# A change to a kernel

A Trainium2 kernel in raw Bass. Each change is traced through the code before it is run; then its result is given, and at the end why.

## The inputs

From the reference program:

~~~python
kernel_name = 'mk_early_fusion_d1_tok_img768_r4_66c0dc'
~~~

The reference program's inputs, by name, type and shape:

~~~text
x: float32 [16, 3, 128, 128]
txt: float32 [16, 32, 192]
L0_tok_conv_w: float32 [192, 3, 16, 16]
L0_tok_conv_b: float32 [192]
L0_tok_wq: float32 [192, 192]
L0_tok_bq: float32 [192]
L0_tok_wk: float32 [192, 192]
L0_tok_bk: float32 [192]
L0_tok_wv: float32 [192, 192]
L0_tok_bv: float32 [192]
L0_tok_wo: float32 [192, 192]
L0_tok_bo: float32 [192]
L0_attn_W_in: float32 [192, 768]
L0_attn_conv_w: float32 [4, 1, 384]
L0_attn_conv_b: float32 [384]
L0_attn_W_x: float32 [384, 80]
L0_attn_W_dt: float32 [48, 384]
L0_attn_b_dt: float32 [384]
L0_attn_A_log: float32 [384, 16]
L0_attn_D_param: float32 [384]
L0_attn_W_out: float32 [384, 192]
L0_ffn_w_in: float32 [1024, 192]
L0_ffn_g_in: float32 [192]
L0_ffn_w_out: float32 [192, 512]
L0_ffn_g_out: float32 [512]
~~~

## The kernel

This version passes the check below. Parts that the changes do not touch are left out, as marked.

~~~python
from contextlib import ExitStack
import math
import concourse.bass as bass
from concourse import mybir
F32 = mybir.dt.float32
BF16 = mybir.dt.bfloat16
ALU = mybir.AluOpType
ACT = mybir.ActivationFunctionType
AX = mybir.AxisListType
NB, NP, NT = 16, 64, 32
L = NP + NT
D = 192
F = 96
# ... lines 14 to 18 left out
DI, CT = 384, 3
# ... lines 20 to 29 left out
QB = 4
QT = QB * L
NTL = QT // 128
NQ = NB // QB
PAIR = 2
BLOCK = NS // PAIR
QSTEPS = 3 * BLOCK
STEPS = NQ * QSTEPS
LAST = NQ - 1
# ... lines 39 to 46 left out
MIXER = dict(stats=-32, root=-31, xn=-30, turn=-29, turned=-28, xi0=-28, xi1=-27, xi2=-27, tap0=-27, tap1=-26, tap2=-26,
             cv0=-26, cv1=-25, cv2=-21, tu0=-25, tu1=-24, tu2=-20, us0=-24, us1=-23, us2=-19, x=-18, x_out=-17,
             dt0=-16, dt1=-16, dt2=-16, sp=-15, times_u=-13, later0=-14, later1=-12, later2=-9, edges=-6,
             z0=-14, z1=-13, z2=-13, tz0=-13, tz1=-12, tz2=-12, zs0=-12, zs1=-11, zs2=-11)
FFN = dict(yg0=-15, yg1=-7, yg2=1, out0=2, out1=3, add0=4, add1=5, spread=6, root_in=7, center=7, gain_in=8, max_in=10,
           scale_in=11, quant_in=12, q1=13, q1_out=14, mean_square=24, scale_out=26, quant_out0=27, quant_out1=28,
           q2a=28, q2b=29, q2_out0=29, q2_out1=30, f2a=30, f2b=31, finish0=31, finish1=32)
FFN.update(silu=15)
for i in range(NTL):
    FFN.update({"gate%d" % i: 14, "up%d" % i: 16 + i // 2, "times%d" % i: 17 + i // 2, "square%d" % i: 18 + i // 2,
                "gain%d" % i: 19 + i // 2, "max%d" % i: 21 + i // 2})
AT = {(name, q): QSTEPS * q + r for q in range(1, NQ) for name, r in MIXER.items()}
AT.update({(name, q): QSTEPS * (q + 1) + r for q in range(NQ) for name, r in FFN.items()})
AT.update({("finish0", NQ - 2): STEPS + 12, ("finish1", NQ - 2): STEPS + 13})
AT.update({("q2b", NQ - 1): STEPS + 28, ("q2a", NQ - 1): STEPS + 29, ("f2b", NQ - 1): STEPS + 30, ("f2a", NQ - 1): STEPS + 31,
           ("finish1", NQ - 1): STEPS + 31, ("finish0", NQ - 1): STEPS + 32})
for i in range(NTL):
    AT.update({("gate%d" % i, NQ - 1): STEPS + 14 + i, ("up%d" % i, NQ - 1): STEPS + 14 + i})
AT.update({("out_part", LAST): STEPS - 4})
FIRST_MIXER = dict(stats=0, root=1, xn=2, turn=2, turned=3, xi0=3, xi1=4, xi2=4, tap0=4, tap1=5, tap2=5,
                   cv0=5, cv1=6, cv2=10, tu0=6, tu1=7, tu2=11, us0=7, us1=9, us2=12, x=13, x_out=14, dt0=15, dt1=15, dt2=15, sp=16,
                   times_u=18, later0=17, later1=18, later2=19, edges=21, z0=11, z1=12, z2=12, tz0=12, tz1=13, tz2=13,
                   zs0=13, zs1=14, zs2=15)
AT.update({(name, 1): g for name, g in FIRST_MIXER.items()})
AT.update({("later1", 0): 2, ("times_u1", 0): 3, ("edges1", 0): 4,
           ("later2", 0): 7, ("times_u2", 0): 8, ("edges2", 0): 9})
AT.update({(name, 0): g for name, g in dict(z0=0, z1=0, z2=0, tz0=1, tz1=1, tz2=1, zs0=1, zs1=2, zs2=2).items()})
FIRST_STEP, LAST_STEP = 0, STEPS + 33
# ... lines 75 to 81 stand in the diff
PE_JOBS = (("turn", (("turn", 0), ("turn", 1))), ("xi0", (("xi", 0),)), ("xi1", (("xi", 1),)), ("xi2", (("xi", 2),)),
           ("z0", (("z", 0),)), ("z1", (("z", 1),)), ("z2", (("z", 2),)), ("x", (("x", 0),)),
           ("cv0", (("cv", 0),)), ("cv1", (("cv", 1),)), ("cv2", (("cv", 2),)),
           ("dt0", (("dt", 0),)), ("dt1", (("dt", 1),)), ("dt2", (("dt", 2),)), ("out0", (("out", 0),)), ("out1", (("out", 1),)),
           ("out_part", (("out", 0), ("out", 1))),
           ("q1", (("q1", 0), ("q1", 1))),
           ("gate0", (("gate", 0),)), ("gate1", (("gate", 1),)), ("gate2", (("gate", 2),)),
           ("up0", (("up", 0),)), ("up1", (("up", 1),)), ("up2", (("up", 2),)),
           ("q2a", (("q2", 0), ("q2", 1))), ("q2b", (("q2", 2),)), ("f2a", (("f2", 0),)), ("f2b", (("f2", 1),)))
LAST_READ = {"turn0": "turned", "turn1": "turned", "x0": "x_out", "q10": "q1_out", "q11": "q1_out",
             "q20": "q2_out0", "q21": "q2_out0", "q22": "q2_out1", "f20": "finish0", "f21": "finish1"}
for i in range(NTL):
    LAST_READ.update({"xi%d" % i: "tap%d" % i, "cv%d" % i: "us%d" % i, "z%d" % i: "zs%d" % i, "dt%d" % i: "sp", "out%d" % i: "add%d" % i,
                      "gate%d" % i: "silu", "up%d" % i: "times%d" % i})
JOBS = [("turn", 0, 0), ("turn", 0, 1), ("xi", 0, 0), ("xi", 0, 1), ("xi", 0, 2), ("x", 0, 0), ("dt", 0, 0), ("dt", 0, 1), ("dt", 0, 2)]
# ... lines 97 to 101 left out
WIDE_FROM = JOBS.index(("q2", NQ - 2, 0))
ORDINAL = {key: sum(k[0] == key[0] for k in JOBS[:i + 1]) for i, key in enumerate(JOBS)}
def banks_of_jobs():
    last, of, before = {}, {}, {}
    for i, key in enumerate(JOBS):
        open_ = range(6, 8) if i < FRONT_JOBS else range(5, 8) if i < WIDE_FROM else range(1, 8)
        left = AT.get((LAST_READ["%s%d" % (key[0], key[2])], key[1]), FIRST_STEP - FRONT_JOBS + i)
        of[key] = min(open_, key=lambda k: last.get(k, (FIRST_STEP - 99, k)))
        before[key] = last[of[key]][2] if of[key] in last else None
        last[of[key]] = (left, i, key)
    return of, before
BANK_OF, BEFORE = banks_of_jobs()
def early_fusion(nc, x_cols, txt, cw, vec96, wq, wk, wv, wo, bo, vec128, w_in, w_xd, w_xbc, w_dt, w_out,
                 f_in, f_out, g_in, g_out, cst, out):
    bc_dram = nc.dram_tensor("bc_rows", (NQ, NS, 2, QT), F32).ap()
    with ExitStack() as ctx:
# ... lines 118 to 120 left out
        def sem(name):
            if name not in sems:
                sems[name] = ctx.enter_context(nc.semaphore(name))
            return sems[name]
        CST = sb("cst_sb", [128, 134])
        ident, headmask = CST[:, 0:128], CST[0:F, 128:134]
# ... lines 127 to 142 left out
        w_out_sb = sb("w_out_sb", [128, CT, D])
        f_in_q = sb("f_in_q", [F, 2, 2 * FH], BF16)
        f_out_q = sb("f_out_q", [128, 4, D], BF16)
        g_in_bc = sb("g_in_bc", [128, D])
# ... lines 147 to 156 left out
        h = sb("h", [128, NQ * NTL, D])
# ... lines 158 to 161 left out
        REST = MIX + STEP + NTL * D + 3 * QT
# ... lines 163 to 175 left out
        u, delta, later, du, sres = ([None, None] for _ in range(5))
        for s in range(2):
            u[s], delta[s], later[s], du[s], sres[s] = (tile3() for _ in range(5))
# ... lines 179 to 181 left out
        xn = carve(NTL * D).rearrange("p (i c) -> p i c", i=NTL)
# ... lines 183 to 188 left out
        cw_sb = early[:, 10240:10240 + KT * D].rearrange("p (k n) -> p k n", k=KT)
# ... lines 190 to 197 left out
        ao = carve(2 * D).rearrange("p (s c) -> p s c", s=2)
# ... lines 199 to 201 left out
        wA = carve(4 * 2 * D, F).rearrange("p (w m n) -> p w m n", w=4, m=2)
        wq_sb, wk_sb, wv_sb, wo_sb = (wA[:, i] for i in range(4))
        xq = carve(NTL * D, at=REST).rearrange("p (i c) -> p i c", i=NTL)
# ... lines 205 to 207 left out
        st = carve(NQ * 20 * NTL).rearrange("p (s k i) -> p s k i", s=NQ, k=20)
        dst = carve(NTL * 6).rearrange("p (i c) -> p i c", i=NTL)
        dmv = carve(NQ * NTL * 2).rearrange("p (s i c) -> p s i c", s=NQ, i=NTL)
# ... lines 211 to 213 left out
        def tiles(q, i=slice(0, NTL)):
            return h[:, NTL * q:NTL * (q + 1)][:, i]
        def part(slots, q, m=slice(0, CT)):
            return slots[q % 2][:, m]
        PS = ctx.enter_context(nc.psum_tensor("PS", [128, 8 * 512], F32))
        def bank(i, n=1):
# ... lines 220 to 238 left out
        project_out = bank(5)[:, 0:2 * D]
        def job_bank(*key):
            return bank(BANK_OF[key])
        def job_here(engine, kind, q, i):
            engine.wait_ge(sem("job_" + kind), ORDINAL[kind, q, i])
        def job_left(engine, kind, q, i):
            engine.wait_ge(sem("left_" + kind), ORDINAL[kind, q, i])
# ... lines 246 to 260 left out
        def _(sp):
            def load(name, dst, src):
                sp.dma_start(dst, src).then_inc(sem("ld_" + name), 16)
# ... lines 264 to 278 left out
            for i, rows, n in ((0, 0, 64), (0, 96, 32), (1, 0, 32), (1, 64, 64), (2, 32, 64)):
                load("txt", parts[rows:rows + n, :, i, :], bo.unsqueeze(0).unsqueeze(0).broadcast_to([n, NQ, D]))
# ... lines 281 to 287 left out
            load("mix", w_out_sb[:, :, :], w_out)
            load("g", g_in_bc[:, :], g_in.partition_broadcast(128))
            load("g", g_out_bc[:, :], g_out.partition_broadcast(128))
            def store(q, j):
                sp.wait_ge(sem("left_f2"), ORDINAL["f2", q, j])
                t = slice(2, 3) if j else slice(0, 2)
                sp.dma_start(out[QB * q:QB * (q + 1)].rearrange("b l d -> (b l) d").rearrange("(i p) d -> p i d", p=128)[:, t],
                             tiles(q, t)).then_inc(sem("out_stored"), 16)
# ... lines 296 to 306 left out
            for q in range(NQ):
# ... lines 308 to 311 left out
            store(NQ - 2, 0)
            store(NQ - 2, 1)
            store(NQ - 1, 1)
            store(NQ - 1, 0)
            sp.wait_ge(sem("out_stored"), 32 * NQ)
        @block.gpsimd
        def _(pool):
# ... lines 319 to 342 left out
            def root(q):
                pool.wait_ge(sem("var_b"), q + 1)
                link(P.tensor_scalar(rstd[:, :], bmv[:, :, 1], 1.0, LN_EPS, ALU.mult, ALU.add))
                link(P.tensor_tensor(rstd[:, :], rstd[:, :], minus_half[:, :], ALU.pow))
                link(P.tensor_tensor(nmr[:, :], bmv[:, :, 0], rstd[:, :], ALU.mult))
                P.tensor_scalar(nmr[:, :], nmr[:, :], -1.0, 0.0, ALU.mult, ALU.add).then_inc(sem("norm_b"), 1)
            def times_u(q, m=slice(0, CT)):
                job_left(pool, "dt", q, m if q == 0 else CT - 1)
                P.tensor_tensor(part(du, q, m), part(delta, q, m), part(u, q, m), ALU.mult).then_inc(sem("du_ready"), 1)
            def edges(q, m):
# ... lines 353 to 355 left out
                P.tensor_tensor(part(delta, q, m).rearrange("p (b l) -> p b l", b=QB)[:, :, 0], ones[:, 0:QB],
                                edge[:, m:m + 1].broadcast_to([128, QB]), ALU.mult).then_inc(sem("edges_in"), 1)
            def times_b(g):
# ... lines 359 to 365 left out
                P.tensor_tensor(pair(vR[:, g % VRING]), part(du, q, m).unsqueeze(1).broadcast_to([128, PAIR, QT]),
# ... lines 367 to 371 left out
            def root_in(q):
                S = st[:, q]
                pool.wait_ge(sem("var_ready"), q + 1)
                link(P.tensor_scalar(S[:, 2], dmv[:, q, :, 1], 1.0 + RMS_EPS, RMS_EPS * LN_EPS, ALU.mult, ALU.add))
                ins = P.tensor_tensor(S[:, 2], S[:, 2], minus_half[:, :], ALU.pow)
                if q == LAST:
# ... lines 378 to 380 left out
            def center(q):
                if q:
                    job_here(pool, "q1", q - 1, 1)
                P.tensor_tensor(xq, tiles(q), dmv[:, q, :, 0:1].broadcast_to([128, NTL, D]),
                                ALU.subtract).then_inc(sem("centered"), 1)
            def gain_in(q):
                pool.wait_ge(sem("ld_g"), 16 * LOADS["g"])
                pool.wait_ge(sem("centered"), q + 1)
                P.tensor_tensor(xq, xq, g_in_bc[:, :].unsqueeze(1).broadcast_to([128, NTL, D]), ALU.mult
                                ).then_inc(sem("xg_ready"), 1)
            def scale_in(q):
# ... lines 392 to 397 left out
                P.tensor_scalar(S[:, 6], S[:, 6], 127.0, 0.0, ALU.mult, ALU.add).then_inc(sem("q1_scale"), 1)
# ... lines 399 to 402 left out
            def mean_square(q):
# ... lines 404 to 408 left out
                link(P.tensor_scalar(S[:, 11], S[:, 11], 1.0 / FH, RMS_EPS, ALU.mult, ALU.add))
                link(P.tensor_tensor(S[:, 11], S[:, 11], minus_half[:, :], ALU.pow))
                ins = P.tensor_tensor(S[:, 12], S[:, 11], S[:, 8], ALU.mult)
                if q == LAST:
# ... lines 413 to 415 left out
            def scale_out(q):
# ... lines 417 to 421 left out
                link(P.tensor_scalar(S[:, 15], S[:, 14], 127.0, 0.0, ALU.mult, ALU.add))
# ... lines 423 to 425 left out
            def beside(g):
# ... lines 427 to 440 left out
                for q in due("center", g):
                    if q < LAST:
                        center(q)
                for q in due("gain_in", g):
                    if q < LAST:
                        gain_in(q)
                for q in due("scale_in", g):
                    if q < LAST:
                        scale_in(q)
                for b in range(NTL):
                    for q in due("gain%d" % b, g):
                        if q < LAST:
# ... lines 453 to 455 left out
                for q in due("scale_out", g):
                    if q < LAST:
# ... lines 458 to 469 left out
            for g in range(LAST_STEP):
                if g + 2 < STEPS:
                    times_b(g + 2)
                beside(g)
                if g < STEPS and not on_vector(g):
                    times_c(g)
        @block.tensor
        def _(pe):
            def mm(o_, l_, r_, start, stop):
                return pe.matmul(o_, l_, r_, start=start, stop=stop)
            pe.wait_ge(sem("ld_cw"), 16 * LOADS["cw"])
            for hf in range(2):
                if hf:
                    pe.wait_ge(sem("ld_x1"), 16)
                for m in range(2):
                    for k in range(KT):
                        if hf == 0 and m == 0 and k % 2 == 0:
                            pe.wait_ge(sem("ld_x0_%d" % k), 16)
                        ins = mm(bank(2 * hf + m)[0:F, :], cw_sb[:, k, F * m:F * (m + 1)], xs[hf][:, k, :],
# ... lines 489 to 491 left out
            mm(bank(7)[:, 0:2], ones[:, :], wsum[:, :], True, True).then_inc(sem("wsum_ps"), 1)
            pe.wait_ge(sem("ld_qkv"), 16 * LOADS["qkv"])
            at = 4
            for hf in range(2):
                pe.wait_ge(sem("qkv_sb"), 2 * hf + 2)
                for w in (wq_sb, wk_sb):
                    for m in range(2):
# ... lines 499 to 502 left out
                        for k in range(2):
                            ins = mm(bank(at % 8)[0:F, :], w[:, k, F * m:F * (m + 1)], tT[:, hf, k, :],
# ... lines 505 to 507 left out
            def v_tokens(i):
                hf, s = i // 2, i % 2
                pe.wait_ge(sem("qkv_sb"), 5 + i)
                for b4 in range(4):
                    for par in range(2):
                        for k in range(2):
                            c = (4 * s + b4) * NP
                            ins = mm(bank(4 + i)[64 * par:64 * par + 64, F * b4:F * b4 + F],
# ... lines 516 to 518 left out
            def scores(p):
# ... lines 520 to 525 left out
                for b2 in range(2):
                    for m in range(2):
                        ins = mm(bank(m)[64 * b2:64 * b2 + 64, 0:HPT * NP],
# ... lines 529 to 531 left out
            def turn_prob(p):
# ... lines 533 to 535 left out
                for g in range(6):
                    ins = pe.transpose(bank(2, 2)[:, 128 * g:128 * g + 128], prob[:, p % 2, 128 * g:128 * g + 128],
                                       ident)
                ins.then_inc(sem("pT_ps"), 1)
            def values(p):
# ... lines 541 to 547 left out
                for b2 in range(2):
                    for g in range(6):
                        ins = mm(values_out[64 * b2:64 * b2 + 64, 34 * g:34 * g + 34],
                                 pT[:, p % 2, g, 64 * b2:64 * b2 + 64], vbd[:, 2 * p + b2, g, :], True, True)
                ins.then_inc(sem("o_ps"), 1)
            def turn_out(p):
# ... lines 554 to 556 left out
                for m in range(2):
                    ins = pe.transpose(turned_out[:, 128 * m:128 * m + 128], ao[:, p % 2, F * m:F * (m + 1)], ident)
                ins.then_inc(sem("aoT_ps"), 1)
            def project(p):
                if p == 0:
                    pe.wait_ge(sem("ld_wo"), 16 * LOADS["wo"])
                pe.wait_ge(sem("aoT_sb"), p + 1)
                if p:
                    pe.wait_ge(sem("h_sb"), p)
                turned_all = aoT.rearrange("p m b l -> p m (b l)")
                for k, i in enumerate((1, 2) if p % 2 else (0,)):
                    for m in range(2):
                        ins = mm(project_out[:, D * k:D * (k + 1)], turned_all[:, m, 128 * i:128 * (i + 1)], wo_sb[:, m, :],
                                 m == 0, m == 1)
                ins.then_inc(sem("wo_ps"), 1)
            issued = [0]
            def begin(*key):
# ... lines 574 to 585 stand in the diff
            def turn(q):
                pe.wait_ge(sem("xn_ready"), q + 1)
                for m in range(2):
                    o_ = begin("turn", q, m)
                    for i in range(NTL):
                        ins = pe.transpose(o_[0:F, 128 * i:128 * (i + 1)], xn[:, i, F * m:F * (m + 1)], ident)
                    done(ins, "turn")
            def in_proj(kind, q, j):
                if q == 0 and kind == "xi" and j == 0:
                    pe.wait_ge(sem("ld_mix"), 16 * LOADS["mix"])
                job_left(pe, "turn", q, 1)
                o_ = begin(kind, q, j)
                c = 128 * j + (DI if kind == "z" else 0)
                for m in range(2):
                    ins = mm(o_[:, 0:QT], w_in_sb[:, m, c:c + 128], xnT[:, m, :], m == 0, m == 1)
                done(ins, kind)
            def conv(q, j):
                if q == 1:
                    pe.wait_ge(sem("taps_set"), 1)
                job_left(pe, "xi", q, j)
                o_ = begin("cv", q, j)[:, 0:QT].rearrange("p (b l) -> p b l", b=QB)
                xi = pres[:, j].rearrange("p (b l) -> p b l", b=QB)
                pe.matmul(o_, diagW[:, j, KW, :], ones[:, 0:L].unsqueeze(1).broadcast_to([128, QB, L]), start=True, stop=False,
                          skip_group_check=True)
                for s in range(KW):
                    ins = pe.matmul(o_[:, :, s:L], diagW[:, j, KW - 1 - s, :], xi[:, :, 0:L - s], start=False,
                                    stop=s == KW - 1, skip_group_check=True)
                done(ins, "cv")
            def x_proj(q):
                if q == 0:
                    pe.wait_ge(sem("u_first"), 1)
                else:
                    job_left(pe, "cv", q, CT - 1)
                o_ = begin("x", q, 0)
                for m in range(CT):
                    ins = mm(o_[0:F, 0:QT], w_x_sb[:, m, :], part(u, q, m), m == 0, m == CT - 1)
                done(ins, "x")
            def dt_proj(q, m):
                job_left(pe, "x", q, 0)
                o_ = begin("dt", q, m)
                done(mm(o_[:, 0:QT], w_dt_sb[:, 128 * m:128 * m + 128], xd, True, True), "dt")
            def warm_up(n):
                for _ in range(n):
                    mm(bank(0)[:, 0:QT], ident, ident.unsqueeze(1).broadcast_to([128, NTL, 128]), True, True)
            def out_part(q):
                pe.wait_ge(sem("yg_done"), CT * q + CT - 1)
                for j in range(2):
                    o_ = begin("out", q, j)
                    for k, i in enumerate((2,) if j else (0, 1)):
# ... lines 635 to 640 stand in the diff
                for k, i in enumerate((2,) if j else (0, 1)):
                    ins = pe.matmul(o_[:, D * k:D * (k + 1)], part(sres, q, CT - 1)[:, 128 * i:128 * (i + 1)],
                                    w_out_sb[:, CT - 1, :], start=False, stop=True, skip_group_check=True)
                done(ins, "out")
            def out_proj(q, j):
                pe.wait_ge(sem("yg_done"), CT * (q + 1))
# ... lines 647 to 654 stand in the diff
                    pe.wait_ge(sem("q1_last"), 1)
                else:
                    pe.wait_ge(sem("q1_ready"), 2 * q + j + 1)
                o_ = begin("q1", q, j)[0:F, :].rearrange("p (b m t) -> p b m t", b=2, m=2)
                for k, i in enumerate((2,) if j else (0, 1)):
                    for m in range(2):
                        ins = pe.transpose(o_[:, k, m, :], xq[:, i, F * m:F * (m + 1)], ident)
                done(ins, "q1")
            def ffn_in(kind, q, b):
                job_left(pe, "q1", q, b // 2)
                o_ = begin(kind, q, b)
                c = FH if kind == "gate" else 0
                for m in range(2):
                    ins = mm(o_, qTb[:, b, m, :], f_in_q[:, m, c:c + FH], m == 0, m == 1)
                done(ins, kind)
            def turn_q2(q, b):
                if q == LAST and b:
# ... lines 672 to 674 left out
                o_ = begin("q2", q, b)
                for g in range(4):
                    ins = pe.transpose(o_[:, 128 * g:128 * (g + 1)], yq[:, b, 128 * g:128 * g + 128], ident)
                done(ins, "q2")
            def ffn_out(q, j):
                if q == LAST:
# ... lines 681 to 683 left out
                else:
                    job_left(pe, "q2", q, 1 + j)
                o_ = begin("f2", q, j)
                for k, i in enumerate((2,) if j else (0, 1)):
                    for g in range(4):
                        ins = mm(o_[:, D * k:D * (k + 1)], y2T[:, i, g, :], f_out_q[:, g, :], g == 0, g == 3)
                done(ins, "f2")
            def sum_y(g):
                q, m, j = place(g)
                if j == 0:
                    if g:
                        pe.wait_ge(sem("yg_done"), g // BLOCK)
                    pe.matmul(y_sum, diagD[:, m, :], part(u, q, m), start=True, stop=False, skip_group_check=True)
                summed_ready(pe, g)
                for e in range(PAIR):
                    ins = pe.matmul(y_sum, eighth[:, :], vR[:, g % VRING, QT * e:QT * (e + 1)], start=False, stop=True,
                                    skip_group_check=True)
                ins.then_inc(sem("y_acc"), 1)
            def beside(g):
# ... lines 703 to 716 left out
                for j in range(2):
                    for q in due("out%d" % j, g):
                        if q < LAST:
# ... lines 720 to 722 left out
                for q in due("out_part", g):
                    out_part(q)
                for q in due("q1", g):
                    if q == LAST:
# ... lines 727 to 736 left out
                for q in due("q2b", g):
                    if q == LAST:
# ... lines 739 to 772 left out
            for g in range(FIRST_STEP, LAST_STEP):
                beside(g)
                if 0 <= g < STEPS:
                    sum_y(g)
        @block.scalar
        def _(act):
            A = nc.scalar
# ... lines 780 to 783 left out
            A.activation(av, av, ACT.Exp).then_inc(sem("expA"), 1)
            at = 0
            def evac(dst, bias):
                nonlocal at
                act.wait_ge(sem("qkv_ps"), at + 1)
                A.activation(dst, bank(at % 8)[0:F, :], ACT.Identity, bias=bias).then_inc(sem("qkv_sb"), 1)
# ... lines 790 to 799 left out
            for hf in range(2):
                for s in range(2):
                    act.wait_ge(sem("qkv_ps"), at + 1)
                    for par in range(2):
                        lanes = slice(64 * par, 64 * par + 64)
                        b0 = 8 * hf + 4 * s
                        ins = A.activation(
                            vbd[lanes, b0:b0 + 4, :, 17 * par:17 * par + HD],
                            bank(at % 8)[lanes, 0:4 * F].rearrange("p (b g c) -> p b g c", b=4, g=6), ACT.Copy)
                    ins.then_inc(sem("qkv_sb"), 1)
                    at += 1
            def normed(q):
                act.wait_ge(sem("norm_b"), q + 1)
                if q:
                    job_here(act, "turn", q - 1, 1)
                for i in range(NTL):
                    ins = A.activation(xn[:, i, :], tiles(q, i), ACT.Identity, bias=nmr[:, i:i + 1], scale=rstd[:, i:i + 1])
                ins.then_inc(sem("xn_ready"), 1)
            def turned(q):
                for m in range(2):
                    job_here(act, "turn", q, m)
                    A.activation(xnT[:, m, :], job_bank("turn", q, m)[0:F, 0:QT], ACT.Copy).then_inc(sem("left_turn"), 1)
            def first_tap(q, j):
                job_here(act, "xi", q, j)
                A.activation(part(u, q, j), job_bank("xi", q, j)[:, 0:QT], ACT.Identity, bias=convb[:, j:j + 1],
                             scale=convw[:, j, KW - 1:KW]).then_inc(sem("tap_ready"), 1)
            def xi_out(q, j):
                job_here(act, "xi", q, j)
                if q >= 2:
                    job_here(act, "cv", q - 1, j)
                A.activation(pres[:, j, :], job_bank("xi", q, j)[:, 0:QT], ACT.Copy).then_inc(sem("left_xi"), 1)
            def tanh_u(q, j):
                job_here(act, "cv", q, j)
                if q >= 2:
                    act.wait_ge(sem("v_ready"), QSTEPS * (q - 1))
                A.activation(part(du, q, j), job_bank("cv", q, j)[:, 0:QT], ACT.Tanh, scale=0.5).then_inc(sem("tu_ready"), 1)
            def tanh_z(q, j):
                job_here(act, "z", q, j)
                if q >= 2:
                    job_here(act, "out", q - 2, 1)
                A.activation(part(sres, q, j), job_bank("z", q, j)[:, 0:QT], ACT.Tanh, scale=0.5).then_inc(sem("tz_ready"), 1)
            def tanh_first():
                job_left(act, "xi", 0, CT - 1)
                A.activation(part(du, 0), part(u, 0), ACT.Tanh, scale=0.5).then_inc(sem("tu_first"), 1)
            def x_out(q):
                job_here(act, "x", q, 0)
                if q:
                    act.wait_ge(sem("bc_stored"), 32 * q)
                A.activation(xdbc[:, :], job_bank("x", q, 0)[0:F, 0:QT], ACT.Identity, scale=0.5).then_inc(sem("left_x"), 1)
                job_left(act, "x", q, 0)
# ... lines 850 to 852 left out
            def softplus(q, m):
                job_here(act, "dt", q, m)
                A.activation(part(delta, q, m), job_bank("dt", q, m)[:, 0:QT], ACT.Softplus, bias=bdt[:, m:m + 1]
                             ).then_inc(sem("left_dt"), 1)
            def decay(g):
                q, m, j = place(g)
                if j == 0:
                    act.wait_ge(sem("edges_in"), CT * q + m + 1)
                if g >= 2:
                    released(act, g - 2)
                for e in range(PAIR):
                    ins = A.activation(state_of(g, e), part(delta, q, m), ACT.Exp, scale=Aneg[:, PAIR * j + e, m:m + 1])
                ins.then_inc(sem("a_ready"), 1)
            def guards(g):
                q, m, j = place(g)
                if j == 0:
                    act.wait_ge(sem("later_ready"), CT * q + m + 1)
                lt = part(later, q, m).rearrange("p (b l) -> p b l", b=QB)
                for e in range(PAIR):
                    ins = A.activation(
# ... lines 873 to 878 stand in the diff
                    ins = A.activation(xq[:, b, :], xq[:, b, :], ACT.Identity, bias=MAGIC,
                                       scale=st[:, q, 6, b:b + 1])
                    if b:
                        ins.then_inc(sem("q1_ready"), 1)
            def q1_out(q):
                if q:
                    job_here(act, "up", q - 1, NTL - 1)
                for j in range(2):
                    job_here(act, "q1", q, j)
                    t = slice(2, 3) if j else slice(0, 2)
                    A.activation(qTb[:, t].rearrange("p i m t -> p (i m t)"),
                                 job_bank("q1", q, j)[0:F, 0:256 if j else 512], ACT.Identity, bias=-MAGIC
                                 ).then_inc(sem("left_q1"), 1)
            def silu_gate(q, b):
                job_here(act, "gate", q, b)
                if b == 0:
                    act.wait_ge(sem("in_scale"), q + 1)
                if q:
                    job_here(act, "q2", q - 1, b)
                A.activation(sg[:, b, :], job_bank("gate", q, b), ACT.Silu, scale=st[:, q, 8, b:b + 1]
                             ).then_inc(sem("left_gate"), 1)
            def square(q, b):
                job_left(act, "up", q, b)
                if NTL * q + b >= 2:
                    act.wait_ge(sem("sq_done"), NTL * q + b - 1)
                A.activation(sq[:, b % 2], yf[:, b, :], ACT.Square, accum_out=st[:, q, 9, b:b + 1]
                             ).then_inc(sem("sq_done"), 1)
            def quant_out(q, b):
                act.wait_ge(sem("q2_scale"), q + 1)
                job_left(act, "up", q, NTL - 1)
                A.activation(yq[:, b, :], yf[:, b, :], ACT.Identity, bias=MAGIC, scale=st[:, q, 15, b:b + 1]
                             ).then_inc(sem("q2_ready"), 1)
            def q2_out(q, b):
                if q and b == 0:
                    job_here(act, "f2", q - 1, 1)
                job_here(act, "q2", q, b)
                A.activation(y2T[:, b].rearrange("p g t -> p (g t)"), job_bank("q2", q, b), ACT.Identity,
                             bias=-MAGIC).then_inc(sem("left_q2"), 1)
            def beside(g):
                for q in due("xn", g):
                    normed(q)
                for q in due("turned", g):
                    turned(q)
                for j in range(CT):
                    for q in due("tap%d" % j, g):
                        xi_out(q, j)
                for j in range(CT):
                    for q in due("tu%d" % j, g):
                        tanh_u(q, j)
                for j in range(CT):
                    for q in due("tz%d" % j, g):
                        tanh_z(q, j)
                for q in due("x_out", g):
                    x_out(q)
# ... lines 933 to 938 stand in the diff
                for q in due("quant_in", g):
                    quant_in(q)
                for q in due("q1_out", g):
                    q1_out(q)
                for q in due("silu", g):
                    for b in range(NTL):
                        silu_gate(q, b)
                        if q == LAST and b:
                            square(q, b - 1)
                for b in range(NTL):
                    for q in due("square%d" % b, g):
                        if q < LAST or b == NTL - 1:
                            square(q, b)
                for half in range(2):
                    for q in due("quant_out%d" % half, g):
                        if q < LAST:
                            quant_out(q, 2 * half)
                            if half == 0:
                                quant_out(q, 1)
                        elif half == 0:
                            quant_out(q, 0)
                for half in range(2):
                    for q in due("q2_out%d" % half, g):
                        if q < LAST:
# ... lines 963 to 965 left out
                        elif half == 0:
                            q2_out(q, 0)
            for i in range(PAIRS + 3):
# ... lines 969 to 972 left out
                if i == 8:
                    tanh_first()
                    A.activation(warm[:, 0:1], v128[:, 0:1], ACT.Softplus)
                    x_out(0)
                p = i - 1
                if 0 <= p < PAIRS:
# ... lines 979 to 981 left out
                    A.activation(pT[:, p % 2].rearrange("p g q -> p (g q)"), bank(2, 2)[:, 0:768], ACT.Copy
                                 ).then_inc(sem("pT_sb"), 1)
                p = i
                if p < PAIRS:
                    act.wait_ge(sem("s_read"), p + 1)
                    A.activation(prob[:, p % 2], prob[:, p % 2], ACT.Exp, scale=float(HD) ** -0.5
                                 ).then_inc(sem("p_ready"), 1)
                p = i - 2
                if 0 <= p < PAIRS:
# ... lines 991 to 993 left out
                    for m in range(2):
                        b = 2 * (p % 2)
                        ins = A.activation(aoT[:, m, b:b + 2, 0:NP],
# ... lines 997 to 1004 left out
                if i == 8:
                    for m in range(CT):
                        softplus(0, m)
                    A.activation(warm[:, 1:2], v128[:, 0:1], ACT.Exp)
# ... lines 1009 to 1013 left out
            for g in range(LAST_STEP):
                if g + 1 < STEPS:
                    decay(g + 1)
                upto = min(STEPS, g + (1 if scalar_work(g) >= 4 else 3), guarded + 2)
# ... lines 1018 to 1022 left out
        def _(dve):
# ... lines 1024 to 1036 left out
            for m in range(CT):
                V.tensor_scalar(diagD[:, m, :], ident, dpar[:, m:m + 1], 0.25, ALU.mult, ALU.mult)
            V.tensor_scalar(eighth[:, :], ident, 0.125, None, ALU.mult)
            for m in range(CT):
                for k in range(KW):
                    V.tensor_scalar(diagW[:, m, k, :], ident, convw[:, m, k:k + 1], None, ALU.mult)
                ins = V.tensor_scalar(diagW[:, m, KW, :], ident, convb[:, m:m + 1], None, ALU.mult)
            ins.then_inc(sem("taps_set"), 1)
            dve.wait_ge(sem("ld_ffn"), 16 * LOADS["ffn"])
            V.tensor_reduce(wsum[0:F, 0:1], f_in_raw, AX.X, ALU.add, apply_absolute_value=True)
            V.tensor_reduce(wsum[:, 1:2], f_out_raw, AX.X, ALU.add, apply_absolute_value=True
# ... lines 1048 to 1055 left out
            V.tensor_scalar(wmean[:, 0:1], bank(7)[:, 0:1], 1.0 / (2 * FH * D), Q_EPS, ALU.mult, ALU.max)
            V.tensor_scalar(wmean[:, 1:2], bank(7)[:, 1:2], 1.0 / (FH * D), Q_EPS, ALU.mult, ALU.max
# ... lines 1058 to 1060 left out
            for raw, n, lanes, i, quantized in ((f_in_raw, 2048, F, 0, f_in_q[:, :, :]), (f_out_raw, 768, 128, 1, f_out_q[:, :, :])):
                tmp = f_tmp[0:lanes, 0:n]
                link(V.tensor_scalar(tmp, raw, wscale[0:lanes, i:i + 1], MAGIC, ALU.mult, ALU.add))
# ... lines 1064 to 1086 left out
            def add_bo(p):
# ... lines 1088 to 1090 left out
                here = tiles(p // 2, slice(1, 3) if p % 2 else slice(0, 1))
                n = 2 if p % 2 else 1
                V.tensor_tensor(here, project_out[:, 0:D * n].rearrange("p (i c) -> p i c", i=n), here, ALU.add
                                ).then_inc(sem("h_sb"), 1)
            def spread_b(q):
# ... lines 1096 to 1098 left out
                for b in range(NTL):
                    ins = V.bn_stats(bst[:, b, :], tiles(q, b))
# ... lines 1101 to 1104 left out
            def conv(q, j):
                job_here(dve, "xi", q, j)
                xi = job_bank("xi", q, j)[:, 0:QT].rearrange("p (b l) -> p b l", b=QB)
                xv = part(u, q, j).rearrange("p (b l) -> p b l", b=QB)
                dve.wait_ge(sem("tap_ready"), CT * q + j + 1)
                for s in range(1, KW):
                    ins = V.scalar_tensor_tensor(xv[:, :, s:L], xi[:, :, 0:L - s], convw[:, j, KW - 1 - s:KW - s],
                                                 xv[:, :, s:L], ALU.mult, ALU.add)
# ... lines 1113 to 1115 left out
            def silu_z(q, j):
                job_here(dve, "z", q, j)
                dve.wait_ge(sem("tz_ready"), CT * q + j + 1)
                V.scalar_tensor_tensor(part(sres, q, j), part(sres, q, j), 1.0, job_bank("z", q, j)[:, 0:QT],
                                       ALU.add, ALU.mult).then_inc(sem("left_z"), 1)
            def silu_first():
                dve.wait_ge(sem("tu_first"), 1)
                V.scalar_tensor_tensor(part(u, 0), part(du, 0), 1.0, part(u, 0), ALU.add, ALU.mult
                                       ).then_inc(sem("u_first"), 1)
            def silu_u(q, j):
                job_here(dve, "cv", q, j)
# ... lines 1127 to 1130 left out
                V.scalar_tensor_tensor(part(u, q, j), part(du, q, j), 1.0, job_bank("cv", q, j)[:, 0:QT],
                                       ALU.add, ALU.mult).then_inc(sem("left_cv"), 1)
            def sum_later(q, m, keeping):
                job_left(dve, "dt", q, m)
                if (q, m) == (0, 1):
                    dve.wait_ge(sem("keep_set"), 2)
                for c in range(0, QT, HALF):
                    ins = V.tensor_tensor_scan(part(later, q, m)[:, c:c + HALF][:, ::-1], keeping[:, ::-1],
                                               part(delta, q, m)[:, c:c + HALF][:, ::-1], 0.0, ALU.mult, ALU.add)
                ins.then_inc(sem("later_ready"), 1)
            def scan(g):
# ... lines 1142 to 1144 left out
                V.tensor_tensor_scan(h_, h_, vR[:, g % VRING], 0.0, ALU.mult, ALU.add).then_inc(sem("scan_done"), 1)
            def guard_states(g):
                dve.wait_ge(sem("g_ready"), g + 1)
                dve.wait_ge(sem("scan_done"), g + 1)
                if on_vector(g):
                    V.scalar_tensor_tensor(states(g), gR[:, g % GRING], 1.0, states(g), ALU.add, ALU.mult
                                           ).then_inc(sem("guarded_here"), 1)
                else:
                    V.scalar_tensor_tensor(vR[:, g % VRING], gR[:, g % GRING], 1.0, states(g), ALU.add, ALU.mult
                                           ).then_inc(sem("guarded"), 1)
            def times_c(g):
                dve.wait_ge(sem("guarded_here"), count(True, g))
                dve.wait_ge(sem("bc_here%d" % (g % BLOCK)), 16 * (g // QSTEPS + 1))
                V.tensor_tensor(pair(vR[:, g % VRING]), pair(states(g)), rows_of(g, 1), ALU.mult).then_inc(sem("c_vector"), 1)
            def gate(q, m):
# ... lines 1160 to 1175 stand in the diff
                ins.then_inc(sem("var_ready"), 1)
            def center_last(q):
                dve.wait_ge(sem("ld_g"), 16 * LOADS["g"])
# ... lines 1179 to 1186 stand in the diff
                dve.wait_ge(sem("max_in"), q + 1)
                dve.wait_ge(sem("root_last"), 1)
                link(V.tensor_tensor(S[:, 4], S[:, 3], S[:, 2], ALU.mult))
                link(V.tensor_scalar(S[:, 4], S[:, 4], Q_EPS, None, ALU.max))
                link(V.reciprocal(S[:, 5], S[:, 4]))
                V.scalar_tensor_tensor(S[:, 6], S[:, 5], 127.0, S[:, 2], ALU.mult, ALU.mult).then_inc(sem("q1_scale"), 1)
                V.tensor_scalar(S[:, 8], S[:, 4], wmean[:, 0:1], 1.0 / 127.0, ALU.mult, ALU.mult).then_inc(sem("in_scale"), 1)
            def quant_in_last(q):
                dve.wait_ge(sem("q1_scale"), q + 1)
                for b in range(2, NTL):
                    ins = V.tensor_scalar(xq[:, b, :], xq[:, b, :], st[:, q, 6, b:b + 1], MAGIC, ALU.mult, ALU.add)
                ins.then_inc(sem("q1_last"), 1)
            def gain_last(q, b):
                dve.wait_ge(sem("sq_done"), NTL * q + b + 1)
                V.tensor_tensor(yf[:, b], yf[:, b], g_out_bc[:, :], ALU.mult).then_inc(sem("yg_ready"), 1)
# ... lines 1202 to 1211 left out
            def q2_out_last(q, b):
                job_here(dve, "q2", q, b)
                V.tensor_scalar(y2T[:, b].rearrange("p g t -> p (g t)"), job_bank("q2", q, b), MAGIC, None, ALU.subtract
                                ).then_inc(sem("y2_last"), 1)
            def quant_out_last(q, b):
                dve.wait_ge(sem("q2_scale"), q + 1)
                V.tensor_scalar(yq[:, b, :], yf[:, b, :], st[:, q, 15, b:b + 1], MAGIC, ALU.mult, ALU.add
                                ).then_inc(sem("q2_last"), 1)
            def max_in(q):
                dve.wait_ge(sem("xg_ready"), q + 1)
                V.tensor_reduce(st[:, q, 3], xq, AX.X, ALU.max, apply_absolute_value=True).then_inc(sem("max_in"), 1)
            def times_up(q, b):
                job_here(dve, "up", q, b)
                job_left(dve, "gate", q, b)
                if q:
                    dve.wait_ge(sem("q2_ready"), NTL * (q - 1) + b + 1)
                V.tensor_tensor(yf[:, b, :], job_bank("up", q, b), sg[:, b, :], ALU.mult).then_inc(sem("left_up"), 1)
            def max_out(q, b):
                dve.wait_ge(sem("yg_ready"), NTL * q + b + 1)
                V.tensor_reduce(st[:, q, 10, b:b + 1], yf[:, b, :], AX.X, ALU.max, apply_absolute_value=True
# ... lines 1232 to 1237 stand in the diff
                                                 st[:, q, 16, i:i + 1], tiles(q, i), ALU.mult, ALU.add)
                ins.then_inc(sem("left_f2"), 1)
            def amid(g):
                for m in range(CT):
                    for q in due("later%d" % m, g):
                        sum_later(q, m, kept(g % 2))
            def after(g):
                for q in due("stats", g):
                    spread_b(q)
                for j in range(CT):
                    for q in due("conv%d" % j, g):
                        conv(q, j)
                for m in range(CT):
                    for q in due("yg%d" % m, g):
                        gate(q, m)
                for j in range(CT):
                    for q in due("us%d" % j, g):
                        silu_u(q, j)
# ... lines 1256 to 1264 stand in the diff
                    if q == LAST:
                        center_last(q)
                for q in due("max_in", g):
                    max_in(q)
                for q in due("scale_in", g):
                    if q == LAST:
                        scale_in_last(q)
                        quant_in_last(q)
                for b in range(NTL):
                    for q in due("times%d" % b, g):
                        if q < LAST:
                            times_up(q, b)
                        elif b == 0:
                            times_up(q, 0)
# ... lines 1279 to 1286 left out
                for b in range(NTL):
                    for q in due("max%d" % b, g):
                        if q < LAST:
                            max_out(q, b)
                for q in due("scale_out", g):
                    if q == LAST:
# ... lines 1293 to 1322 left out
            for g in range(STEPS):
# ... lines 1324 to 1331 left out
            for g in range(STEPS, LAST_STEP):
                amid(g)
                after(g)
def _lay_out(x, txt, L0_tok_conv_w, L0_tok_conv_b, L0_tok_wq, L0_tok_bq, L0_tok_wk, L0_tok_bk, L0_tok_wv, L0_tok_bv,
# ... lines 1336 to 1339 left out
    def tiles(w, k):
        w = np.asarray(w)
        return np.ascontiguousarray(w.reshape(k, w.shape[0] // k, -1).transpose(1, 0, 2))
# ... lines 1343 to 1354 left out
    return {
        "x_cols": np.ascontiguousarray(x_cols.transpose(2, 1, 0, 3)),
        "txt": np.asarray(txt),
        "cw": tiles(np.asarray(L0_tok_conv_w).reshape(192, 768).T, 6),
        "vec96": np.concatenate([cols(L0_tok_conv_b, 2), cols(L0_tok_bq, 2), cols(L0_tok_bk, 2), cols(L0_tok_bv, 2)], 1),
        "wq": tiles(np.asarray(L0_tok_wq).T, 2),
        "wk": tiles(np.asarray(L0_tok_wk).T, 2),
        "wv": tiles(wv_t, 2),
        "wo": tiles(np.asarray(L0_tok_wo).T, 2),
# ... lines 1364 to 1366 left out
        "w_in": tiles(L0_attn_W_in, 2),
        "w_xd": tiles(W_x[:, 0:48], 3),
        "w_xbc": tiles(W_x[:, 48:80], 3),
        "w_dt": np.asarray(L0_attn_W_dt),
        "w_out": tiles(L0_attn_W_out, 3),
        "f_in": tiles(np.asarray(L0_ffn_w_in).T, 2),
        "f_out": tiles(np.asarray(L0_ffn_w_out).T, 4),
# ... lines 1374 to 1392 left out
~~~

## The check

Each version is built for the chip and then run in the instruction-level simulator with its race detector on. The run must end, and the outputs must be finite and agree with the reference within bounds. A version can fail by a data race, a semaphore race, a deadlock, NaN or inf, wrong values, a read of memory that it has not written, or a refusal by the build. The simulator fills memory that was never written with NaN and refuses most reads of bytes that still belong to an earlier tile.

## Change 1, to the kernel above

~~~diff
--- before.py
+++ after.py
@@ -75,7 +75,7 @@
 def due(name, g):
     return [q for q in range(NQ) if AT.get((name, q)) == g]
 SCALAR_WORK = dict(xn=3, turned=2, tap0=1, tap1=1, tap2=1, tu0=1, tu1=1, tu2=1, tz0=1, tz1=1, tz2=1, x_out=1, sp=6,
-                   quant_in=3, q1_out=2, silu=5, square0=1, square1=1, square2=1, quant_out0=2,
+                   add0=1, add1=1, quant_in=3, q1_out=2, silu=5, square0=1, square1=1, square2=1, quant_out0=2,
                    quant_out1=1, q2_out0=2, q2_out1=1)
 def scalar_work(g):
     return sum(n for name, n in SCALAR_WORK.items() for q in due(name, g))
@@ -574,12 +574,16 @@
                 assert JOBS[issued[0]] == key, (JOBS[issued[0]], key)
                 issued[0] += 1
                 before = BEFORE[key]
-                if before:
+                if before == ("out", LAST, 1):
+                    pe.wait_ge(sem("xg_ready"), NQ)
+                elif before:
                     job_left(pe, *before)
                 elif JOBS.index(key) >= WIDE_FROM:
                     pe.wait_ge(sem("yg_done"), CT * NQ)
                 elif BANK_OF[key] == 5:
                     pe.wait_ge(sem("h_sb"), PAIRS)
+                if before and before[0:2] == ("out", LAST):
+                    pe.wait_ge(sem("h_last"), before[2] + 1)
                 return job_bank(*key)
             def done(ins, kind):
                 ins.then_inc(sem("job_" + kind), 1)
@@ -635,6 +639,7 @@
                         for m in range(CT - 1):
                             pe.matmul(o_[:, D * k:D * (k + 1)], part(sres, q, m)[:, 128 * i:128 * (i + 1)],
                                       w_out_sb[:, m, :], start=k == 0 and m == 0, stop=False, skip_group_check=True)
+                        pe.matmul(o_[:, D * k:D * (k + 1)], ident, tiles(q, i), start=False, stop=False, skip_group_check=True)
             def out_rest(q, j):
                 pe.wait_ge(sem("yg_done"), CT * (q + 1))
                 o_ = job_bank("out", q, j)
@@ -647,8 +652,8 @@
                 o_ = begin("out", q, j)
                 for k, i in enumerate((2,) if j else (0, 1)):
                     for m in range(CT):
-                        ins = mm(o_[:, D * k:D * (k + 1)], part(sres, q, m)[:, 128 * i:128 * (i + 1)], w_out_sb[:, m, :],
-                                 m == 0, m == CT - 1)
+                        mm(o_[:, D * k:D * (k + 1)], part(sres, q, m)[:, 128 * i:128 * (i + 1)], w_out_sb[:, m, :], m == 0, False)
+                    ins = mm(o_[:, D * k:D * (k + 1)], ident, tiles(q, i), False, True)
                 done(ins, "out")
             def turn_q1(q, j):
                 if q == LAST and j:
@@ -873,6 +878,12 @@
                         gR[:, g % GRING, QT * e:QT * (e + 1)].rearrange("p (b l) -> p b l", b=QB)[:, :, 0:L - 1],
                         lt[:, :, 1:L], ACT.Tanh, bias=HALF_LN_GUARD, scale=Ahalf[:, PAIR * j + e, m:m + 1])
                 ins.then_inc(sem("g_ready"), 1)
+            def add_out(q, j):
+                job_here(act, "out", q, j)
+                here = tiles(q, slice(2, 3) if j else slice(0, 2))
+                n = 1 if j else 2
+                A.activation(here, job_bank("out", q, j)[:, 0:D * n].rearrange("p (i c) -> p i c", i=n), ACT.Copy
+                             ).then_inc(sem("h_last" if q == LAST else "left_out"), 1)
             def quant_in(q):
                 act.wait_ge(sem("q1_scale"), q + 1)
                 for b in range(2 if q == LAST else NTL):
@@ -933,6 +944,9 @@
                 for q in due("sp", g):
                     for m in range(CT):
                         softplus(q, m)
+                for j in range(2):
+                    for q in due("add%d" % j, g):
+                        add_out(q, j)
                 for q in due("center", g):
                     if q == LAST:
                         A.activation(warm[:, 2:3], v128[:, 0:1], ACT.Silu)
@@ -1160,16 +1174,17 @@
                 dve.wait_ge(sem("y_acc"), QSTEPS * q + BLOCK * (m + 1))
                 job_left(dve, "z", q, m)
                 V.tensor_tensor(part(sres, q, m), y_sum, part(sres, q, m), ALU.mult).then_inc(sem("yg_done"), 1)
-            def add_out(q, j):
-                job_here(dve, "out", q, j)
-                here = tiles(q, slice(2, 3) if j else slice(0, 2))
-                n = 1 if j else 2
-                V.tensor_tensor(here, job_bank("out", q, j)[:, 0:D * n].rearrange("p (i c) -> p i c", i=n), here, ALU.add
-                                ).then_inc(sem("left_out"), 1)
+            def added(q, b):
+                if q < LAST:
+                    return tiles(q, b)
+                return job_bank("out", q, b // 2)[:, D * (b % 2):D * (b % 2 + 1)]
             def spread(q):
-                job_left(dve, "out", q, 1)
+                if q < LAST:
+                    job_left(dve, "out", q, 1)
                 for b in range(NTL):
-                    ins = V.bn_stats(dst[:, b, :], tiles(q, b))
+                    if q == LAST and b != 1:
+                        job_here(dve, "out", q, b // 2)
+                    ins = V.bn_stats(dst[:, b, :], added(q, b))
                 link(ins)
                 for b in range(NTL):
                     ins = V.bn_aggr(dmv[:, q, b, :], dst[:, b, :])
@@ -1179,8 +1194,10 @@
                 job_here(dve, "q1", q - 1, 1)
                 dve.wait_ge(sem("var_ready"), q + 1)
                 for b in range(NTL):
-                    ins = V.scalar_tensor_tensor(xq[:, b, :], tiles(q, b), dmv[:, q, b, 0:1], g_in_bc[:, :],
+                    ins = V.scalar_tensor_tensor(xq[:, b, :], added(q, b), dmv[:, q, b, 0:1], g_in_bc[:, :],
                                                  ALU.subtract, ALU.mult)
+                    if b == 1:
+                        ins.then_inc(sem("left_out"), 1)
                 ins.then_inc(sem("xg_ready"), 1)
             def scale_in_last(q):
                 S = st[:, q]
@@ -1232,6 +1249,8 @@
                                 ).then_inc(sem("max_done"), 1)
             def finish(q, j):
                 job_here(dve, "f2", q, j)
+                if q == LAST:
+                    dve.wait_ge(sem("h_last"), 2)
                 dve.wait_ge(sem("out_scale"), q + 1)
                 for k, i in enumerate((2,) if j else (0, 1)):
                     ins = V.scalar_tensor_tensor(tiles(q, i), job_bank("f2", q, j)[:, D * k:D * (k + 1)],
@@ -1256,9 +1275,6 @@
                 for j in range(CT):
                     for q in due("zs%d" % j, g):
                         silu_z(q, j)
-                for j in range(2):
-                    for q in due("add%d" % j, g):
-                        add_out(q, j)
                 for q in due("spread", g):
                     spread(q)
                 for q in due("gain_in", g):
~~~

### Trace

1. The diff, hunk by hunk.
- `SCALAR_WORK`: gains `add0=1, add1=1`, which feed `scalar_work(g)` and the guard lookahead.
- `begin`: a bank last used by `("out", LAST, 1)` waits `xg_ready` at NQ, and banks of `("out", LAST, *)` also wait `h_last`.
- `out_part` and `out_proj`: an identity matmul adds `tiles(q, i)` into the `out` bank.
- Scalar: a new `add_out` copies the bank to `h` and increments `left_out`, or `h_last` for LAST. `beside` calls it after softplus.
- Vector: `add_out` is removed, with its calls. `added` is new. `spread` and `center_last` read PSUM for LAST, and `center_last` increments `left_out` at b == 1. `finish` of LAST waits `h_last` at 2.

2. Lookahead. NQ = 4 and LAST = 3. The slice `W_x[:, 48:80]` holds 32 columns for B and C, so NS = 16, BLOCK = 8, QSTEPS = 24, STEPS = 96. Does the new weight cross the `>= 4` threshold? At offset +4 of a later block: `quant_out1` (28 − 24) is 1, `tu2` (−20 + 24) is 1 and `add0` is 1, total 3. At +5: `q2_out0` is 2 and `add1` is 1, total 3. The threshold is not reached, so guard issue does not move.

3. Operands of the identity matmul. `ident` is `CST[:, 0:128]` and `tiles(q, i)` is [128, 192]. The output `o_[:, D*k:D*(k+1)]` is [128, 192], with contraction over 128 partitions. ident.T @ h is h itself, and two such regions take 384 of 512 fp32 columns of one bank. The shapes are legal.

4. Accumulation flags in `out_proj`. For k = 0: m = 0 starts, m = 1, 2 accumulate, then `mm(..., ident, tiles(q, i), False, True)` ends the group. For k = 1, m = 0 starts and clears the bank's bits. Does that lose k = 0? The Trainium skill's PSUM page says the clear touches bits, not data, and k = 0 receives no further matmul. Each product is complete.

5. Flags in `out_part`. Start is `k == 0 and m == 0`, so k = 1 finds clear bits and overwrites at m = 0, then adds m = 1. The new line is indented inside the k loop, so each region gets h once, with `start=False`. `out_rest` then adds m = 2 with `stop=True`. No second start occurs in that bank between, and the residual is added exactly once.

6. Is `h` final when PE reads it? Before any `out` of q, PE ran `turn(q)`, behind `xn_ready`. That follows `normed(q)` behind `norm_b`, after Pool's `root` behind `var_b`, after Vector's `bn_stats` of `tiles(q, b)`. The add of the projection precedes those statistics. The read is ordered by that chain.

7. Does the Scalar write of `h` overtake a reader? `job_here(act, "out", q, j)` waits for the increment on the job's last matmul, and the Trainium skill says matmuls complete in program order, so PE's reads of those tiles are done. `normed(q)` is ordered through `xn_ready`, which PE's `turn(q)` waits for before any `out` of q, and `spread_b` is ordered through `norm_b`. Later, for q < LAST, Vector's `spread` still waits `job_left(dve, "out", q, 1)`. Pool's `center` is behind `var_ready` through `root_in`. For LAST, `finish` waits `sem("h_last"), 2`. Every printed reader of the new `h` has a wait.

8. Count `left_out`. Scalar gives 2 for each of q = 0, 1, 2, so 6. `center_last` gives the seventh, at b == 1, when both tiles of job 0 have been read. Can 7 arrive before Scalar's 6? Vector has already passed `job_left(dve, "out", 2, 1)`, value 6, in `spread(2)`. The increments are ordered. The eighth never comes, and its only printed waiter would be `begin`, which takes `xg_ready` at NQ instead. `xg_ready` gets three from Pool and one from `center_last` after b = 2, totalling 4.

9. Banks of LAST. From `("q2", 2, 0)` banks 1 to 7 open. Unused banks 1 to 4 take q2 0, 1, 2 and f2 0, while f2 1 takes the remaining front bank, left before STEPS + 4. Then q1 of LAST takes the `out` 0 bank (left +4) and the `out` 1 bank (left +5, lowest index). Waits: `left_out` 7 and `h_last` 1 for the first; `xg_ready` 4 and `h_last` 2 for the second. Both Vector's and Scalar's reads are covered before PE overwrites.

10. Can Scalar now stall in a cycle? At +4 `add0` waits for out 0, issued by PE at +2 after `yg2`, done by Vector at +1. `cv2` at +3 needs `tu2`, which `beside` issues before `add0`. At +4 q2 0 can take out 0's bank and wait for `add0`. Its reader `q2_out0` is at +5, after `add0`, and `add1` at +5 precedes it, waiting only on PE's job of +3. For LAST, `add0` and `add1` need only `out_rest`, and `center_last` needs `q1` of q = 2 and `var_ready`. None depends on a later Scalar instruction. No cycle appears in the printed lines.

11. Legality on Vector. `bn_stats` reads [128, 192] fp32 from PSUM. `scalar_tensor_tensor` takes PSUM, an SBUF pointer and SBUF `g_in_bc`: one PSUM tensor, within the limit. Tile b = 2 maps to job 1, column 0; b = 1 to job 0, column 192. These agree with `out_part`. The waits at b = 0 and b = 2 cover all three.

12. Two engines on one bank. For LAST, Scalar's `add_out` and Vector's `bn_stats` both wait only on `job_out` and read the same bank, and nothing orders these reads. The Trainium skill's PSUM page says even reads by two engines collide on the chip. Does this fail the check? No memory value depends on their order, as neither writes the bank. Whether the simulator's detector reports read against read is not settled by the printed lines. Scalar reaches out 0 two steps before Vector in the schedule, but out 1's copy may be near. This remains the one open hazard.

13. Other values. `wmean` and scales are untouched. Copy on Scalar passes fp32 through. The residual's sum order changes only rounding, well below a quantization step for most values. The hidden branch calling `out_rest` is left out, and the calls it must make are unchanged.

14. Weighing. Semaphore counts, bank reuse, flags and order of `h` all close. The riskiest new access is Vector's direct read of the last `out` banks beside Scalar's copy. PE's overwrite is closed off by `pe.wait_ge(sem("h_last"), before[2] + 1)` with `xg_ready`. The read pair itself is unordered and would be reported as a bank conflict only if reads count. A pass is the likelier forecast, with a race as the runner-up.

Verdict before the run: it passes the check (chance of passing: 70 in 100).

### Result

The version failed with a data race.

~~~text
PsumBankConflict: PSUM bank conflict (core 0): Activation READ(PS) and the earlier DVE READ(PS) both use PSUM bank 6, partitions 0-31, and nothing orders them: the earlier instruction is DVE instruction #449 and engine Activation is only synchronized with DVE instructions through #447.
Prior Instruction I-4272 : DVE BNStats out=[dt.float32@big_set+25974:[[29616, 128], [1, 6]]] in=[dt.float32@PS_set+3264:[[4096, 128], [1, 192]]] 
Current Instruction I-3081 : ACT Activation wait:S[job_out]>=7 out=[dt.float32@h_set+1728:[[2304, 128], [1, 384]]] in=[dt.float32@PS_set+3072:[[4096, 128], [1, 384]], 0, 1, 0] func=ActivationFunctionType.Copy  update:S[h_last]++1
~~~

## Trying a fix

Step 12 found it. Bank 6 holds out 0 of LAST: I-3081 is `add_out`, past `job_out` 7; I-4272 (DVE #449) is `bn_stats` of `added(q, 1)`, offset 192, while Activation knows DVE only through #447. `center_last` reads it too, so both copies need `xg_ready` at NQ.

~~~diff
--- before.py
+++ after.py
@@ -881,4 +881,6 @@
             def add_out(q, j):
                 job_here(act, "out", q, j)
+                if q == LAST:
+                    act.wait_ge(sem("xg_ready"), NQ)
                 here = tiles(q, slice(2, 3) if j else slice(0, 2))
                 n = 1 if j else 2
@@ -947,5 +949,10 @@
                 for j in range(2):
                     for q in due("add%d" % j, g):
-                        add_out(q, j)
+                        if q < LAST:
+                            add_out(q, j)
+                for q in due("max_in", g):
+                    if q == LAST:
+                        add_out(q, 0)
+                        add_out(q, 1)
                 for q in due("center", g):
                     if q == LAST:
~~~

`xg_ready` reaches 4 only after `center_last`, so every Vector read of both banks precedes Scalar's copies, and `h_last` still guards PE and `finish`. The copies move to STEPS + 10, behind Scalar's `q2_out` of quarter 2 and before `quant_in`, so Vector's center at +7 needs nothing behind the new wait. The bank table is unchanged. A deadlock through a left-out line, or a fault the first one hid, remains possible but less likely. Chance of passing: 86 in 100.

The patched version passed the check.

The run confirms that the version passes with both copies of LAST behind `xg_ready` at NQ; it was not run on a chip. The wait cures the fault. `center_last` runs at the `gain_in` step, STEPS + 8, and not at +7 as the try says; that is still before the copies at STEPS + 10. For `out` 0 the wait orders more than needed, since `left_out` at 7 already follows Vector's last read of that bank. Given up is the overlap of these copies with Vector's statistics and centering. Neither the wait nor the move to the `max_in` step was tested alone.

## Why change 1 failed

The rule is that two engines may not access one PSUM bank in the same 32-partition quadrant unordered, even when neither writes it. The check reports such a pair, and `job_out` orders each reader only after PE.

Before the change Vector alone read the `out` banks: its own `add_out` wrote the sum to `h`, and `spread` and `center_last` read `h` in SBUF.

The chip would be harmed if the reads overlap in time: the Trainium skill's PSUM page measures Scalar read against Vector read in one bank × quadrant as `PSUM_COLLISION`, mostly with wrong data. Whether they overlap on a chip was not run.

The trace in hindsight. Step 12 found the exact pair, then judged it wrongly. It argued that "No memory value depends on their order, as neither writes the bank", and left the detector "not settled". The PSUM page cited in that same step says colliding readers mostly get wrong data, so values can depend on it, and the result counts the unordered pair of reads as a data race.

The remark that "Scalar reaches out 0 two steps before Vector in the schedule" orders nothing. `add0` is at +4 and `spread` at +6, but steps are only places in each engine's queue; the message has Vector's read as the earlier one.

Step 14 left the point open again: "would be reported as a bank conflict only if reads count". For the chip the page already says that they count, and the result shows it for the check.

Step 9's bank assignment rests on a `JOBS` order that is not fully printed; the message confirms only that `out` 0 of LAST is in bank 6. Step 10 also turns one wait round: it says that `cv2` needs `tu2`, but `tanh_u` waits `job_here(act, "cv", q, j)`, so `tu2` needs `cv2`; neither the first run nor that of the patched version reported a deadlock. The counts of steps 2 and 8 hold.

To carry over. When a change lets a second engine read a PSUM bank directly, look for waits that order the two readers themselves: a shared wait on the producing matmul does not order them, and the Trainium skill's PSUM page counts simultaneous reads in one bank × quadrant as a collision.
